# A change to a kernel

A Trainium2 kernel in raw Bass. Each change is traced through the code before it is run; then its result is given, and at the end why.

## The inputs

The reference program's inputs, by name, type and shape:

~~~text
x: float32 [16, 64, 256]
ctx_1024: float32 [16, 1601, 256]
itok_BxS2_0_2047: int32 [16, 1601]
mask_SxS2_ik0: int32 [64, 1601]
L0_xattn_in_proj_weight: float32 [768, 256]
L0_xattn_in_proj_bias: float32 [768]
L0_xattn_out_proj_weight: float32 [256, 256]
L0_xattn_out_proj_bias: float32 [256]
L0_xattn_lambda_q1: float32 [8]
L0_xattn_lambda_k1: float32 [8]
L0_xattn_lambda_q2: float32 [8]
L0_xattn_lambda_k2: float32 [8]
L0_attn_w_qkv: float32 [256, 3072]
L0_attn_w_out: float32 [1024, 256]
L0_attn_ln_g: float32 [256]
L0_attn_ln_b: float32 [256]
L0_attn_mem_beta: float32 [1, 16, 1, 1]
L0_ffn_gate_kernel: float32 [256, 16]
L0_ffn_gate_bias: float32 [16]
L0_ffn_w_gate: float32 [16, 256, 128]
L0_ffn_w_up: float32 [16, 256, 128]
L0_ffn_w_down: float32 [16, 128, 256]
L0_ffn_sw_gate: float32 [256, 256]
L0_ffn_sw_up: float32 [256, 256]
L0_ffn_sw_down: float32 [256, 256]
L1_xattn_Wq: float32 [256, 256]
L1_xattn_bq: float32 [256]
L1_xattn_Wk: float32 [256, 256]
L1_xattn_bk: float32 [256]
L1_xattn_Wv: float32 [256, 256]
L1_xattn_bv: float32 [256]
L1_xattn_Wo: float32 [256, 256]
L1_xattn_bo: float32 [256]
L1_attn_W_q: float32 [256, 256]
L1_attn_W_k: float32 [256, 256]
L1_attn_W_v: float32 [256, 256]
L1_attn_W_o: float32 [256, 256]
L1_attn_W_down_kv: float32 [256, 64]
L1_attn_W_up_k: float32 [64, 256]
L1_attn_W_up_v: float32 [64, 256]
L1_ffn_w1: float32 [1024, 256]
L1_ffn_conv_w: float32 [1024, 1, 3]
L1_ffn_conv_b: float32 [1024]
L1_ffn_w2: float32 [256, 1024]
L2_xattn_Wq: float32 [256, 256]
L2_xattn_bq: float32 [256]
L2_xattn_Wk: float32 [256, 256]
L2_xattn_bk: float32 [256]
L2_xattn_Wv: float32 [256, 256]
L2_xattn_bv: float32 [256]
L2_xattn_Wo: float32 [256, 256]
L2_xattn_bo: float32 [256]
L2_attn_gamma: float32 [256]
L2_attn_beta: float32 [256]
L2_attn_A: float32 [256]
L2_attn_W_in: float32 [256, 512]
L2_attn_b_in: float32 [512]
L2_attn_W_out: float32 [256, 256]
L2_attn_b_out: float32 [256]
L2_ffn_router_w: float32 [8, 256]
L2_ffn_expert_w1: float32 [8, 1024, 256]
L2_ffn_expert_b1: float32 [8, 1024]
L2_ffn_expert_w2: float32 [8, 256, 1024]
L2_ffn_expert_b2: float32 [8, 256]
L3_xattn_Wq: float32 [256, 256]
L3_xattn_bq: float32 [256]
L3_xattn_Wk: float32 [256, 256]
L3_xattn_bk: float32 [256]
L3_xattn_Wv: float32 [256, 256]
L3_xattn_bv: float32 [256]
L3_xattn_Wo: float32 [256, 256]
L3_xattn_bo: float32 [256]
L3_attn_W_in: float32 [1024, 256]
L3_attn_conv_w: float32 [512, 4]
L3_attn_conv_b: float32 [512]
L3_attn_W_x: float32 [48, 512]
L3_attn_W_dt: float32 [512, 16]
L3_attn_b_dt: float32 [512]
L3_attn_A_log: float32 [512, 16]
L3_attn_Dp: float32 [512]
L3_attn_W_out1: float32 [512, 1024]
L3_attn_W_out2: float32 [256, 512]
L3_ffn_ln_w: float32 [256]
L3_ffn_Wg: float32 [256, 8]
L3_ffn_bg: float32 [8]
L3_ffn_W1a: float32 [8, 256, 1024]
L3_ffn_b1a: float32 [8, 1024]
L3_ffn_W1b: float32 [8, 256, 1024]
L3_ffn_b1b: float32 [8, 1024]
L3_ffn_W2: float32 [8, 1024, 256]
L3_ffn_b2: float32 [8, 256]
~~~

## The kernel

This version passes the check below. Parts that the changes do not touch are left out, as marked.

~~~python
from contextlib import ExitStack
import numpy as np
import concourse.bass as bass
from concourse import mybir
F32 = mybir.dt.float32
BF16 = mybir.dt.bfloat16
I32 = mybir.dt.int32
U32 = mybir.dt.uint32
ALU = mybir.AluOpType
ACT = mybir.ActivationFunctionType
AX = mybir.AxisListType
P = 128
B, S, D = 16, 64, 256
T = B * S
# ... lines 15 to 24 left out
    def __init__(self, engine, sem, base=0):
        self.engine, self.sem, self.base, self.n = engine, sem, base, 0
# ... lines 27 to 40 left out
        self.psum = ctx.enter_context(nc.psum_tensor("psum_all", [P, 8, 512], F32))
# ... lines 42 to 78 left out
def normalise(env, src, transpose=True, gain=None, shift=None, rms=False, eps=1e-5, early=None):
# ... lines 80 to 82 left out
    with ExitStack() as ctx:
# ... lines 84 to 89 left out
        with nc.Block() as block:
# ... lines 91 to 128 left out
            def _(act):
# ... lines 130 to 135 left out
                for t in range(NT):
                    act.wait_ge(turned, t + 1)
                    here = slice(t * P, (t + 1) * P)
                    if not rows:
                        nc.scalar.copy(env.xt[:, :, here],
# ... lines 141 to 146 left out
def add_projected(env, o_rows, w_o, scale=1.0):
    nc = env.nc
    o_turned, o_ready, out_filled, out_free = (env.sem(n) for n in ("o_turned", "o_ready", "out_filled", "out_free"))
    with ExitStack() as ctx:
        o_t = env.sbuf("o_t", [P, DC, T], ctx=ctx)
        with nc.Block() as block:
            @block.tensor
            def _(pe):
# ... lines 155 to 161 left out
                for t in range(NT):
# ... lines 163 to 165 left out
                    for k in range(DC):
                        mm = nc.tensor.matmul(env.psum[:, 4 + t % 4, 0:D], o_t[:, k, t * P:(t + 1) * P], w_o[:, k, :],
# ... lines 168 to 170 left out
            def _(act):
                for b in range(B):
                    act.wait_ge(o_turned, b + 1)
                    nc.scalar.mul(o_t[:, :, b * S:(b + 1) * S],
# ... lines 175 to 197 left out
def add_token_rows(env, w_o, scale):
    nc = env.nc
    turned, o_ready, filled, free = (env.sem(n) for n in ("rows_turned", "rows_ready", "out_filled", "out_free"))
    with ExitStack() as ctx:
        o_t = env.sbuf("o_t", [P, DC, T], ctx=ctx)
        with nc.Block() as block:
            @block.tensor
            def _(pe):
# ... lines 206 to 212 left out
                for t in range(NT):
# ... lines 214 to 216 left out
                    for k in range(DC):
                        mm = nc.tensor.matmul(env.psum[:, 4 + t % 4, 0:D], o_t[:, k, t * P:(t + 1) * P], w_o[:, k, :],
# ... lines 219 to 221 left out
            def _(act):
                for t in range(NT):
                    act.wait_ge(turned, t + 1)
                    nc.scalar.mul(o_t[:, :, t * P:(t + 1) * P],
# ... lines 226 to 233 left out
def cross_attention(env, pre, wq, wk, wv, wo, bq, bk, bv, bo, lambdas=None, mask=None):
# ... lines 235 to 237 left out
    PAIRS, CUTS = 4, 4
    ROUNDS = PAIRS * CUTS
    W = ROUNDS * H2
    OW = S * H2
# ... lines 242 to 257 left out
    v_filled, v_ready = env.sem("v_filled"), env.sem("v_ready")
# ... lines 259 to 262 left out
    o_copied, o_turned, o_taken = env.sem("o_copied"), env.sem("o_turned"), env.sem("o_taken")
# ... lines 264 to 266 left out
    with ExitStack() as ctx:
# ... lines 268 to 287 left out
        o_t = sb("o_feature_major", [P, 4 * OW])
# ... lines 289 to 312 left out
        normalise(env, env.x, early=first_loads)
# ... lines 314 to 321 left out
        with nc.Block() as block:
            @block.sync
            def _(sp):
                sp.wait_ge(ctx_loaded, 16)
                sp.dma_start(ctx_t[:, 1, :, :], env.dram["ctx_t"][1]).then_inc(ctx_loaded, 16)
                def step(s, keys, maxima, outputs):
                    if s.at % 2 == 0 and outputs and (s.i is not None):
                        source = env.dram["ctx_t"][bass.ds(s.batch(1, 2), 1)].rearrange("o p c n -> p (o c) n")
                        sp.wait_ge(v_filled, s.batch(GV, GV))
# ... lines 331 to 351 left out
            def _(pe):
# ... lines 353 to 364 left out
                def project_values(s, g):
# ... lines 366 to 372 left out
                    mm.then_inc(v_filled, 1)
# ... lines 374 to 437 left out
                def turn_max(s, pair):
                    pe.wait_ge(nm_split, s.count(PAIRS, pair + 1))
                    if pair == 3 and s.at % 2 == 0:
                        pe.wait_ge(o_taken, s.batch(1, 1))
# ... lines 442 to 450 left out
                def turn_outputs(s, maxima):
# ... lines 452 to 454 left out
                    for g in range(4):
                        mm = nc.tensor.transpose(env.psum[0:OW, SMALL, g * P:(g + 1) * P],
                                                 o_t[:, g * OW:(g + 1) * OW], env.ident[:, :])
# ... lines 458 to 492 left out
            def _(act):
# ... lines 494 to 498 left out
                def step(s, keys, maxima, outputs):
                    for r in range(ROUNDS):
# ... lines 501 to 509 left out
                        if keys:
                            for done, c in K_ROUND.items():
                                if done + 1 == r:
                                    at, width = key_cut[c]
                                    act.wait_ge(k_rest, s.count(CUTS, 2 * CUTS + c + 1))
                                    nc.scalar.copy(k_parts[:, 1, at:at + width], k_left[:, 0:width]).then_inc(k_mid, 1)
# ... lines 516 to 522 left out
                    if outputs and s.at % 2:
                        act.wait_ge(pv_done, s.count(ROUNDS, ROUNDS))
                        nc.scalar.copy(o_t[:, :], env.psum[:, O_BANK, 0:4 * OW]).then_inc(o_copied, 1)
                run_steps(act, step)
            @block.vector
            def _(dve):
# ... lines 529 to 531 left out
                dve.sem_inc(o_taken, 1)
# ... lines 533 to 571 left out
                def take_values(s, g):
                    tiles = min(2, KT - 2 * g)
                    rows = P if tiles == 2 else LAST_KEYS
                    dve.wait_ge(v_filled, s.batch(GV, g + 1))
# ... lines 576 to 617 left out
                def take_outputs(s):
# ... lines 619 to 625 left out
                    if lambdas:
# ... lines 627 to 631 left out
                        nc.vector.tensor_tensor(out, out, o_second[:, :, :], ALU.add).then_inc(o_taken, 1)
                    else:
                        nc.vector.tensor_tensor(out, turned[0:S, :, 0:HD],
                                                inverse[0:S, :, None].to_broadcast([S, HEADS, HD]), ALU.mult
                                                ).then_inc(o_taken, 1)
# ... lines 637 to 687 left out
        return env.sbuf(name, shape, ctx=ctx)
# ... lines 689 to 919 left out
        normalise(env, env.x, transpose=False, early=early)
        normalise(env, env.xn, gain="l3f_ln_w", rms=True, eps=float(np.finfo(np.float32).eps))
    expert_ffn(env, norm, "logits", 8, 8, 1, 8, ACT.Silu, "l3f_router", "l3f_bias", "l3f_w1a", "l3f_w1b", "l3f_w2",
               ["l3f_b1a", "l3f_b1b"], "l3f_b2")
def l1_attn(env):
# ... lines 925 to 927 left out
    R = HEADS // 2
# ... lines 929 to 933 left out
    exp_done, turned, turned_taken, pv_done, o_taken, chain_s = (
        env.sem(n) for n in ("exp_done", "turned", "turned_taken", "pv_done", "o_taken", "chain"))
    with ExitStack() as ctx:
# ... lines 937 to 953 left out
        with nc.Block() as block:
# ... lines 955 to 992 left out
            def _(act):
                for n in range(4):
                    act.wait_ge(filled, n + 1)
                    nc.scalar.copy(q_t[:, n // 2, n % 2 * HALF:(n % 2 + 1) * HALF], env.bank(n)).then_inc(taken_a, 1)
                for h in range(2):
                    act.wait_ge(lat_filled, h + 1)
                    nc.scalar.copy(lat_t[:, h * HALF:(h + 1) * HALF], env.psum[0:LAT, h, :]).then_inc(lat_taken, 1)
                for n in range(4):
                    act.wait_ge(up_filled, n + 1)
                    nc.scalar.copy(k_t[:, n // 2, n % 2 * HALF:(n % 2 + 1) * HALF], env.bank(2 + n)).then_inc(up_a, 1)
# ... lines 1003 to 1014 left out
        with nc.Block() as block:
# ... lines 1016 to 1026 left out
            def _(pe):
                with pe.Fori(0, B // 2) as i:
# ... lines 1029 to 1046 left out
                    for e in range(2):
                        pe.wait_ge(turned_taken, 2 * i + e + 1)
                        pe.wait_ge(o_taken, 2 * i)
# ... lines 1050 to 1055 left out
            def _(act):
                with act.Fori(0, B // 2) as i:
# ... lines 1058 to 1061 left out
                    for e in range(2):
                        act.wait_ge(turned, 2 * i + e + 1)
                        act.wait_ge(pv_done, 2 * i)
                        nc.scalar.copy(probs_t[:, e, :, :].rearrange("p r n -> p (r n)"),
# ... lines 1066 to 1068 left out
            def _(dve):
                with dve.Fori(0, B // 2) as i:
# ... lines 1071 to 1082 left out
                    for e in range(2):
                        dve.wait_ge(exp_done, 2 * i + e + 1)
                        dve.wait_ge(o_taken, 2 * i)
                        chain(nc.vector.tensor_reduce(total[:, e, :], probs[:, e, :, :], AX.X, ALU.add))
                        chain(nc.vector.reciprocal(inverse[:, e, :], total[:, e, :]))
                    for e in range(2):
# ... lines 1089 to 1093 left out
                        nc.vector.tensor_tensor(out[:, :, 1, :], o_psum[S:P, :, HD:2 * HD],
                                                inverse[S:P, e, :, None].to_broadcast([S, R, HD]), ALU.mult
                                                ).then_inc(o_taken, 1)
# ... lines 1097 to 1099 left out
    normalise(env, env.x, transpose=False)
# ... lines 1101 to 1121 left out
        normalise(env, env.xn, gain="l2a_gamma", shift="l2a_beta")
# ... lines 1123 to 1193 left out
def l1_ffn(env):
    nc = env.nc
    normalise(env, env.x, transpose=False)
# ... lines 1197 to 1202 left out
        env.sem(n) for n in ("x_turned", "x_taken", "up_filled", "scaled", "conv_step", "conved", "h_ready",
                             "ones_ready"))
    turned, quantised, int_turned, int_taken, out_filled, added, q_chain = (
        env.sem(n) for n in ("turned", "quantised", "int_turned", "int_taken", "out_filled", "added", "quant_chain"))
    with ExitStack() as ctx:
# ... lines 1208 to 1230 left out
        with nc.Block() as block:
# ... lines 1232 to 1285 left out
            def _(act):
                for t in range(NT):
                    act.wait_ge(x_turned, t + 1)
                    nc.scalar.copy(env.xt[:, :, t * P:(t + 1) * P],
# ... lines 1290 to 1322 left out
        with nc.Block() as block:
# ... lines 1324 to 1352 left out
            def _(act):
                for t in range(NT):
# ... lines 1355 to 1357 left out
                    nc.scalar.copy(h_int_t[:, t % 2, :, :].rearrange("p f n -> p (f n)"),
# ... lines 1359 to 1385 left out
def l3_attn(env):
# ... lines 1387 to 1394 left out
    with ExitStack() as ctx:
# ... lines 1396 to 1402 left out
        with ExitStack() as inner:
# ... lines 1404 to 1414 left out
            with nc.Block() as block:
# ... lines 1416 to 1460 left out
                def _(act):
# ... lines 1462 to 1467 left out
                    for h in range(2):
                        act.wait_ge(dbl_filled, h + 1)
                        nc.scalar.copy(x_dbl[:, h * HALF:(h + 1) * HALF], env.psum[0:XD, 4 + h, :]
# ... lines 1471 to 1514 left out
        with ExitStack() as inner:
# ... lines 1516 to 1527 left out
            with nc.Block() as block:
# ... lines 1529 to 1550 left out
                def _(act):
                    act.wait_ge(zeroed, 1)
                    with act.Fori(0, N // 2) as i:
                        for e in range(2):
                            act.wait_ge(picked, i * 6 + (3 * e + 3))
                            for c in range(IC):
# ... lines 1557 to 1561 left out
                                nc.scalar.copy(decay[:, n % 2, 0:T:S], zeros[:, :]).then_inc(reset, 1)
# ... lines 1563 to 1621 left out
        with nc.Block() as block:
# ... lines 1623 to 1639 left out
            @block.tensor
            def _(pe):
                pe.wait_ge(rep_ready, IC)
                for n in range(2 * IC):
                    m, here = n // 2, slice(n % 2 * HALF, (n % 2 + 1) * HALF)
                    for k in range(IC):
                        nc.tensor.matmul(env.bank(n), d_rep[:, k, :], u[:, k, here], start=(k == 0), stop=False)
                    nc.tensor.matmul(env.bank(n), neg_a_t[C_AT:C_AT + N, m * P:(m + 1) * P], x_dbl[C_AT:C_AT + N, here],
                                     start=False, stop=True, tile_position=(C_AT, 0)).then_inc(t_filled, 1)
                pe.wait_ge(loaded, 32)
                pe.wait_ge(gated_y, IC)
                pe.wait_ge(t_taken, 2 * IC)
                for n in range(2 * IC):
                    m, here = n // 2, slice(n % 2 * HALF, (n % 2 + 1) * HALF)
                    if n >= 4:
                        pe.wait_ge(h_ready, n - 3)
                    for k in range(2 * IC):
                        mm = nc.tensor.matmul(env.bank(n % 4), w_out1[:, k, m * P:(m + 1) * P],
                                              (y if k < IC else y_t)[:, k % IC, here],
                                              start=(k == 0), stop=(k == 2 * IC - 1))
                    mm.then_inc(h_filled, 1)
                pe.wait_ge(h_ready, 2 * IC)
                for t in range(NT):
                    if t >= 4:
                        pe.wait_ge(added, t - 3)
                    for k in range(IC):
                        mm = nc.tensor.matmul(env.psum[:, 4 + t % 4, 0:D], h1[:, k, t * P:(t + 1) * P], w_out2[:, k, :],
                                              start=(k == 0), stop=(k == IC - 1))
                    mm.then_inc(out_filled, 1)
            @block.scalar
            def _(act):
                for n in range(2 * IC):
                    act.wait_ge(t_filled, n + 1)
                    nc.scalar.copy(y_t[:, n // 2, n % 2 * HALF:(n % 2 + 1) * HALF], env.bank(n)).then_inc(t_taken, 1)
                act.wait_ge(gated_y, IC)
                for n in range(2 * IC):
                    act.wait_ge(h_filled, n + 1)
                    nc.scalar.activation(h1[:, n // 2, n % 2 * HALF:(n % 2 + 1) * HALF], env.bank(n % 4), ACT.Relu
                                         ).then_inc(h_ready, 1)
def l0_attn(env):
    nc = env.nc
    normalise(env, env.x, transpose=False)
    normalise(env, env.xn, gain="l0a_gain", shift="l0a_shift")
    SEG, DH = 32, 64
    PAIRS = HEADS // 2
    HT = 2 * NT
    sem = env.sem
    (consts_loaded, w_loaded, w_out_loaded, beta_ready, cleared) = (
        sem(n) for n in ("consts_loaded", "w_loaded", "w_out_loaded", "beta_ready", "cleared"))
    (projected, feature_ready, sin_ready, cos_ready, roped, elu_ready, v_filled, v_taken, s_filled, t_filled,
     z_filled, s_taken, t_taken, shifted, exp_done, weights_s, wt_ready, pv_filled, o_taken, chain_s,
     out_filled, added) = (
        sem(n) for n in ("projected", "feature_ready", "sin_ready", "cos_ready", "roped", "elu_ready", "v_filled",
                         "v_taken", "s_filled", "t_filled", "z_filled", "s_taken", "t_taken", "shifted", "exp_done",
                         "weights_chain", "wt_ready", "pv_filled", "o_taken", "chain", "out_filled", "added"))
    with ExitStack() as ctx:
        def sb(name, shape, dtype=F32):
            return env.sbuf(name, shape, dtype, ctx)
        w = sb("w_qkv", [P, DC, 5, P])
        w_out = sb("w_out", [P, PAIRS, D])
        cos, sin, causal = sb("cos", [P, S]), sb("sin", [P, S]), sb("causal", [P, SEG])
        z_col = sb("z_col", [P, 2])
        beta, rest = sb("beta", [P, HEADS]), sb("one_minus_beta", [P, HEADS])
        roped_t, sin_part, expo, relu, elu = (sb(n, [P, 2, T]) for n in ("roped", "sin_part", "expo", "relu", "elu"))
        v = sb("v", [P, NT, P])
        local, memory = sb("local", [P, HT, SEG]), sb("memory", [P, HT, SEG])
        peak, total, inverse, m_total, m_inverse = (sb(n, [P, HT]) for n in ("peak", "total", "inverse", "m_total",
                                                                            "m_inverse"))
        weight_t = sb("weight_t", [P, HT, P])
        o_t = sb("o_t", [P, PAIRS, T])
        loads = [(cos[:, :], "rope_cos"), (sin[:, :], "rope_sin"), (causal[:, :], "causal"), (z_col[:, :], "z_col")]
        L = 10
        def banks(k, n):
            return env.psum[:, k:k + n, :].rearrange("p k n -> p (k n)")
        with nc.Block() as block:
            @block.sync
            def _(sp):
                for dst, src in loads:
                    sp.dma_start(dst, env.dram[src]).then_inc(consts_loaded, 16)
                sp.dma_start(beta[:, :], env.dram["l0a_beta"].partition_broadcast(P)).then_inc(consts_loaded, 16)
# ... lines 1720 to 1726 stand in the diff
            def _(pe):
                pe.wait_ge(consts_loaded, 16 * (len(loads) + 1))
                def project(j):
                    for h in range(2):
                        for k in range(DC):
                            mm = nc.tensor.matmul(env.bank(2 * j + h), w[:, k, j, :],
                                                  env.xt[:, k, h * HALF:(h + 1) * HALF],
                                                  start=(k == 0), stop=(k == DC - 1))
                    mm.then_inc(projected, 1)
                def project_values(c):
                    pe.wait_ge(cos_ready, c * 2 + 1)
                    for t in range(NT):
                        for k in range(DC):
                            mm = nc.tensor.matmul(env.psum[:, t // 4, t % 4 * P:(t % 4 + 1) * P],
                                                  env.xt[:, k, t * P:(t + 1) * P], w[:, k, 4, :],
                                                  start=(k == 0), stop=(k == DC - 1))
                    mm.then_inc(v_filled, 1)
                def attend(c, more):
                    pe.wait_ge(v_taken, c + 1)
                    for part, (ready, x) in enumerate(((roped, roped_t), (elu_ready, elu))):
                        pe.wait_ge(ready, c * 2 + 2)
                        if part == 1:
                            pe.wait_ge(cos_ready, c * 2 + 2)
                        for h in range(2):
                            rows = slice(DH * h, DH * h + DH)
                            for t in range(NT):
                                here = slice(t * P, (t + 1) * P)
                                mm = nc.tensor.matmul(
                                    env.psum[:, 4 * part + 2 * h + t // 4, t % 4 * P:(t % 4 + 1) * P],
                                    x[rows, 0, here], x[rows, 1, here], start=True, stop=True,
                                    tile_position=(DH * h, 0))
                        mm.then_inc((s_filled, t_filled)[part], 1)
                    pe.wait_ge(s_taken, c * 4 + 4)
                    for t in range(NT):
                        mm = nc.tensor.matmul(env.psum[:, 0, 2 * t:2 * t + 2], elu[:, 0, t * P:(t + 1) * P], z_col[:, :],
                                              start=True, stop=True)
                    mm.then_inc(z_filled, 1)
                    if more:
                        pe.wait_ge(w_loaded, c * 16 + 32)
                        project(1)
# ... lines 1767 to 1790 stand in the diff
                pe.wait_ge(o_taken, PAIRS)
                pe.wait_ge(w_out_loaded, 16)
                for t in range(NT):
                    if t >= 4:
                        pe.wait_ge(added, t - 3)
                    for k in range(PAIRS):
                        mm = nc.tensor.matmul(env.psum[:, t % 4, 0:D], o_t[:, k, t * P:(t + 1) * P], w_out[:, k, :],
                                              start=(k == 0), stop=(k == PAIRS - 1))
                    mm.then_inc(out_filled, 1)
            @block.scalar
            def _(act):
# ... lines 1802 to 1808 stand in the diff
                def take_values(c):
                    act.wait_ge(v_filled, c + 1)
                    nc.scalar.copy(v[:, :, :].rearrange("p t n -> p (t n)"), banks(0, 2)).then_inc(v_taken, 1)
                def finish(c, more):
                    act.wait_ge(shifted, c + 1)
# ... lines 1814 to 1828 stand in the diff
            @block.gpsimd
            def _(pool):
# ... lines 1831 to 1841 stand in the diff
                nc.vector.tensor_scalar(rest[:, :], beta[:, :], -1.0, 1.0, ALU.mult, ALU.add).then_inc(beta_ready, 1)
                dve.wait_ge(beta_ready, 2)
                dve.wait_ge(cleared, 2)
                with dve.Fori(0, PAIRS) as c:
                    chain = Chain(dve, chain_s, c * L)
                    def over_batches(x):
# ... lines 1848 to 1862 stand in the diff
                    dve.wait_ge(s_filled, c + 1)
                    for g in range(4):
                        rows = slice(SEG * g, SEG * g + SEG)
                        nc.vector.scalar_tensor_tensor(local[rows, :, :], s_psum[rows, :, rows], DH ** -0.5,
                                                       causal[rows, None, :].to_broadcast([SEG, HT, SEG]),
                                                       ALU.mult, ALU.add).then_inc(s_taken, 1)
                    dve.wait_ge(s_taken, 4 * c + 4)
                    chain(nc.vector.tensor_reduce(peak[:, :], local[:, :, :], AX.X, ALU.max))
                    nc.vector.tensor_tensor(local[:, :, :], local[:, :, :], peak[:, :, None].to_broadcast(full),
                                            ALU.subtract).then_inc(shifted, 1)
                    dve.wait_ge(t_filled, c + 1)
                    for g in (1, 3):
                        rows = slice(SEG * g, SEG * g + SEG)
                        nc.vector.tensor_copy(memory[rows, :, :], t_psum[rows, :, SEG * (g - 1):SEG * g]
                                              ).then_inc(t_taken, 1)
                    dve.wait_ge(t_taken, 2 * c + 2)
                    chain(nc.vector.tensor_reduce(m_total[:, :], memory[:, :, :], AX.X, ALU.add))
                    dve.wait_ge(z_filled, c + 1)
                    by_head = [P, 2, NT]
                    chain(nc.vector.scalar_tensor_tensor(m_total[:, :].rearrange("p (h t) -> p h t", h=2),
                                                         env.psum[:, 0, 0:HT].rearrange("p (t h) -> p h t", h=2), 1e-6,
                                                         m_total[:, :].rearrange("p (h t) -> p h t", h=2),
                                                         ALU.add, ALU.add))
                    chain(nc.vector.reciprocal(m_inverse[:, :], m_total[:, :]))
                    chain(nc.vector.tensor_tensor(m_inverse[:, :].rearrange("p (h t) -> p h t", h=2),
                                                  m_inverse[:, :].rearrange("p (h t) -> p h t", h=2),
                                                  beta[:, bass.ds(2 * c, 2), None].to_broadcast(by_head), ALU.mult))
                    chain(nc.vector.tensor_tensor(memory[:, :, :], memory[:, :, :],
                                                  m_inverse[:, :, None].to_broadcast(full), ALU.mult))
                    dve.wait_ge(exp_done, c + 1)
                    chain(nc.vector.tensor_reduce(total[:, :], local[:, :, :], AX.X, ALU.add))
                    chain(nc.vector.reciprocal(inverse[:, :], total[:, :]))
                    chain(nc.vector.tensor_tensor(inverse[:, :].rearrange("p (h t) -> p h t", h=2),
                                                  inverse[:, :].rearrange("p (h t) -> p h t", h=2),
                                                  rest[:, bass.ds(2 * c, 2), None].to_broadcast(by_head), ALU.mult))
                    chain(nc.vector.tensor_tensor(local[:, :, :], local[:, :, :],
                                                  inverse[:, :, None].to_broadcast(full), ALU.mult))
                    dve.wait_ge(pv_filled, c)
                    for g in range(4):
                        rows = slice(SEG * g, SEG * g + SEG)
                        nc.vector.transpose(weight_t[rows, :, rows], local[rows, :, :]).then_inc(wt_ready, 1)
                    for g in (1, 3):
                        rows, before = slice(SEG * g, SEG * g + SEG), slice(SEG * (g - 1), SEG * g)
                        nc.vector.transpose(weight_t[before, :, rows], memory[rows, :, :]).then_inc(wt_ready, 1)
                    dve.wait_ge(wt_ready, 6 * c + 6)
                    assert chain.n == L
                for t in range(NT):
                    dve.wait_ge(out_filled, t + 1)
                    nc.vector.tensor_tensor(env.x[:, t, :], env.x[:, t, :], env.psum[:, t % 4, 0:D],
                                            ALU.add).then_inc(added, 1)
def more_layouts(a, out, rows, column):
    for n in ("q", "k", "v", "o"):
        out[f"l1a_w{n}"] = rows(a[f"L1_attn_W_{n}"])
    out["l1a_down"] = rows(a["L1_attn_W_down_kv"])
    out["l1a_up_k"], out["l1a_up_v"] = a["L1_attn_W_up_k"], a["L1_attn_W_up_v"]
    out["l2a_w_in"], out["l2a_w_out"] = rows(a["L2_attn_W_in"]), rows(a["L2_attn_W_out"])
    out["l2a_gamma"], out["l2a_beta"] = column(a["L2_attn_gamma"]), column(a["L2_attn_beta"])
    out["l2a_a"], out["l2a_b_in"] = column(a["L2_attn_A"]), column(a["L2_attn_b_in"])
    out["l2a_b_out"] = a["L2_attn_b_out"]
    out["l1f_w1"], out["l1f_w2"] = rows(a["L1_ffn_w1"].T), rows(a["L1_ffn_w2"].T)
    out["l1f_conv_w"] = a["L1_ffn_conv_w"].reshape(-1, P, 3).transpose(1, 0, 2)
    out["l1f_conv_b"] = column(a["L1_ffn_conv_b"])
    w = a["L3_attn_W_x"].T
    gap = np.zeros((w.shape[0], 16), w.dtype)
    out["l3a_w_x"] = rows(np.concatenate([w[:, 0:16], gap, w[:, 16:32], gap, w[:, 32:48]], axis=1))
    out["l3a_w_in"] = rows(a["L3_attn_W_in"].T)
    out["l3a_conv_w"] = a["L3_attn_conv_w"].reshape(-1, P, 4).transpose(1, 0, 2)
    out["l3a_conv_b"] = column(a["L3_attn_conv_b"])
    out["l3a_w_dt"], out["l3a_b_dt"] = a["L3_attn_W_dt"].T, column(a["L3_attn_b_dt"])
    out["l3a_d"], out["l3a_a"] = column(a["L3_attn_Dp"]), a["L3_attn_A_log"].reshape(-1, P, 16).transpose(1, 0, 2)
    out["l3a_a_t"] = a["L3_attn_A_log"].T
    out["l3a_w_out1"], out["l3a_w_out2"] = rows(a["L3_attn_W_out1"].T), rows(a["L3_attn_W_out2"].T)
    w = a["L0_attn_w_qkv"].reshape(D, 3, 8, P)
    swapped = w.reshape(D, 3, 8, P // 2, 2)[..., ::-1].reshape(w.shape)
    five = np.stack([w[:, 0], swapped[:, 0], w[:, 1], swapped[:, 1], w[:, 2]], axis=2)
    out["l0a_w"] = five.reshape(DC, P, 8, 5, P).transpose(2, 1, 0, 3, 4)
    out["l0a_w_out"] = rows(a["L0_attn_w_out"])
    out["l0a_gain"], out["l0a_shift"] = column(a["L0_attn_ln_g"]), column(a["L0_attn_ln_b"])
    out["l0a_beta"] = a["L0_attn_mem_beta"].reshape(HEADS)
def build(nc, dram, stages=None):
    with ExitStack() as ctx:
        env = Env(nc, ctx, dram)
# ... lines 1945 to 2045 left out
~~~

## The check

Each version is built for the chip and then run in the instruction-level simulator with its race detector on. The run must end, and the outputs must be finite and agree with the reference within bounds. A version can fail by a data race, a semaphore race, a deadlock, NaN or inf, wrong values, a read of memory that it has not written, or a refusal by the build. The simulator fills memory that was never written with NaN and refuses most reads of bytes that still belong to an earlier tile. The race detector takes semaphore waits and drains, with what follows from them, as order. Queue order serves between TensorE's matmuls and transposes, except in the row-tile case below; on another engine it does not order a compute instruction's write after an earlier compute instruction's read, whatever the distance. It also counts as data races, when nothing orders them, two engines on one PSUM bank and 32-partition quadrant, reads included; two matmuls from different row tiles of one tiling mode into one bank and quadrant; and two Pool instructions in which different Q7 cores both read or both write the same 16 partitions, the cores being counted from each operand's start partition. A wait on an engine's compute instruction covers its earlier compute instructions. Most reads of SBUF or PSUM bytes last written under another tensor's name are refused, padding included.

## Change 1, to the kernel above

~~~diff
--- before.py
+++ after.py
@@ -1720,7 +1720,7 @@
                 sp.dma_start(w[:, :, :, :], env.dram["l0a_w"][0]).then_inc(w_loaded, 16)
                 sp.dma_start(w_out[:, :, :], env.dram["l0a_w_out"]).then_inc(w_out_loaded, 16)
                 with sp.Fori(0, PAIRS - 1) as c:
-                    sp.wait_ge(projected, c * 4 + 4)
+                    sp.wait_ge(v_filled, c + 1)
                     sp.dma_start(w[:, :, :, :], env.dram["l0a_w"][bass.ds(c + 1, 1)].rearrange(
                         "o p k j n -> p (o k) j n")).then_inc(w_loaded, 16)
             @block.tensor
@@ -1767,24 +1767,23 @@
                         pe.wait_ge(chain_s, c * L + 3)
                         project(0)
                         pe.wait_ge(t_taken, c * 2 + 2)
-                        project(3)
+                        project(2)
                     pe.wait_ge(wt_ready, c * 6 + 6)
                     for h in range(2):
                         for t in range(NT):
                             mm = nc.tensor.matmul(
-                                env.psum[DH * h:DH * h + DH, 4 + t // 4, t % 4 * P:(t % 4 + 1) * P],
+                                env.psum[DH * h:DH * h + DH, 6 + t // 4, t % 4 * P:(t % 4 + 1) * P],
                                 v[:, t, DH * h:DH * h + DH], weight_t[:, NT * h + t, :], start=True, stop=True,
                                 tile_position=(0, DH * h))
                     mm.then_inc(pv_filled, 1)
                     if more:
+                        pe.wait_ge(o_taken, c + 1)
+                        project(3)
                         project_values(c + 1)
-                        pe.wait_ge(o_taken, c + 1)
-                        project(2)
                 pe.wait_ge(w_loaded, 16)
-                for j in (1, 0, 3):
+                for j in (1, 0, 2, 3):
                     project(j)
                 project_values(0)
-                project(2)
                 with pe.Fori(0, PAIRS - 1) as c:
                     attend(c, more=True)
                 attend(PAIRS - 1, more=False)
@@ -1802,7 +1801,7 @@
                 act.wait_ge(consts_loaded, 16 * (len(loads) + 1))
                 nc.scalar.activation(beta[:, :], beta[:, :], ACT.Sigmoid).then_inc(beta_ready, 1)
                 def features(c, s):
-                    act.wait_ge(projected, c * 4 + (2 * s + 2))
+                    act.wait_ge(projected, c * 4 + (s + 2))
                     at_least(act, elu_ready, c * 2)
                     nc.scalar.activation(expo[:, s, :], banks(4 * s, 2), ACT.Exp)
                     nc.scalar.activation(relu[:, s, :], banks(4 * s, 2), ACT.Relu).then_inc(feature_ready, 1)
@@ -1814,15 +1813,15 @@
                     nc.scalar.activation(local[:, :, :], local[:, :, :], ACT.Exp).then_inc(exp_done, 1)
                     if more:
                         features(c + 1, 0)
+                        features(c + 1, 1)
                     pair = slice(c, c + 1) if isinstance(c, int) else bass.ds(c, 1)
                     act.wait_ge(pv_filled, c + 1)
-                    nc.scalar.copy(o_t[:, pair, :].rearrange("p o n -> p (o n)"), banks(4, 2)).then_inc(o_taken, 1)
+                    nc.scalar.copy(o_t[:, pair, :].rearrange("p o n -> p (o n)"), banks(6, 2)).then_inc(o_taken, 1)
                     if more:
                         take_values(c + 1)
-                        features(c + 1, 1)
                 features(0, 0)
+                features(0, 1)
                 take_values(0)
-                features(0, 1)
                 with act.Fori(0, PAIRS - 1) as c:
                     finish(c, more=True)
                 finish(PAIRS - 1, more=False)
@@ -1831,11 +1830,10 @@
                 nc.gpsimd.memset(weight_t[:, :, :], 0.0).then_inc(cleared, 1)
                 nc.gpsimd.memset(memory[:, :, :], 0.0).then_inc(cleared, 1)
                 with pool.Fori(0, PAIRS) as c:
-                    for s in range(2):
-                        pool.wait_ge(sin_ready, 2 * c + s + 1)
-                        pool.wait_ge(cos_ready, 2 * c + s + 1)
-                        nc.gpsimd.tensor_tensor(roped_t[:, s, :], roped_t[:, s, :], sin_part[:, s, :], ALU.add
-                                                ).then_inc(roped, 1)
+                    pool.wait_ge(sin_ready, 2 * c + 1)
+                    pool.wait_ge(cos_ready, 2 * c + 1)
+                    nc.gpsimd.tensor_tensor(roped_t[:, 0, :], roped_t[:, 0, :], sin_part[:, 0, :], ALU.add
+                                            ).then_inc(roped, 1)
             @block.vector
             def _(dve):
                 dve.wait_ge(beta_ready, 1)
@@ -1848,15 +1846,24 @@
                         return x.rearrange("p (b s) -> p b s", s=S)
                     def table(x):
                         return x[:, None, :].to_broadcast([P, B, S])
-                    for s in range(2):
-                        dve.wait_ge(projected, 4 * c + 2 * s + 1)
+                    def times_sin(s):
+                        dve.wait_ge(projected, 4 * c + (4 if s else 1))
                         nc.vector.tensor_tensor(over_batches(sin_part[:, s, :]), over_batches(banks(4 * s + 2, 2)),
                                                 table(sin), ALU.mult).then_inc(sin_ready, 1)
+                    def times_cos(s):
                         dve.wait_ge(feature_ready, 2 * c + s + 1)
                         nc.vector.tensor_tensor(over_batches(roped_t[:, s, :]), over_batches(banks(4 * s, 2)),
                                                 table(cos), ALU.mult).then_inc(cos_ready, 1)
                         nc.vector.scalar_tensor_tensor(elu[:, s, :], expo[:, s, :], 1.0, relu[:, s, :],
                                                        ALU.min, ALU.add).then_inc(elu_ready, 1)
+                    times_sin(0)
+                    times_cos(0)
+                    times_cos(1)
+                    times_sin(1)
+                    dve.wait_ge(sin_ready, 2 * c + 2)
+                    dve.wait_ge(cos_ready, 2 * c + 2)
+                    nc.vector.tensor_tensor(roped_t[:, 1, :], roped_t[:, 1, :], sin_part[:, 1, :], ALU.add
+                                            ).then_inc(roped, 1)
                     full = [P, HT, SEG]
                     s_psum = banks(0, 4).rearrange("p (r n) -> p r n", n=P)
                     t_psum = banks(4, 4).rearrange("p (r n) -> p r n", n=P)
~~~

### Trace

1. Hunks in order.
   - SP: the wait before reloading `w` moves from `projected` to `v_filled, c + 1`.
   - PE `attend`: `project(2)` (banks 4-5) replaces `project(3)` before the PV matmuls. PV moves from banks 4-5 to 6-7. After PV come the `o_taken` wait, `project(3)` (banks 6-7) and `project_values` (banks 0-1).
   - PE prologue: order 1, 0, 2, 3, then values.
   - ACT `features`: waits `projected` at `4c+s+2`.
   - ACT `finish`: both feature calls precede the PV wait, and the copy reads `banks(6, 2)`. The ACT prologue is reordered alike.
   - Pool: keeps only the s=0 rope add.
   - DVE: order becomes sin(0), cos(0), cos(1), sin(1), then the s=1 rope add, incrementing `roped`.

2. SP reload of `w`. Could a matmul still be reading `w` when the DMA lands? For c=0 the wait is `v_filled` ≥ 1, incremented by the last matmul of `project_values(0)`. In the prologue that follows `project(1)`, `(0)`, `(2)`, `(3)`. In `attend(c)`, `project(3)` then `project_values(c + 1)` are last, so `v_filled` = c+2 covers all five slices of c+1. The TensorE page of the Trainium skill states that MATMULs complete in program order, so the increment stands for them all. The last trip, c=PAIRS-2, needs PAIRS-1 of PAIRS increments. `w_loaded` reaches 32 for c=0, the value `attend(0)` awaits.

3. `projected` counts. New order per head pair: j=1 gives 4c+1, j=0 gives 4c+2, j=2 gives 4c+3, j=3 gives 4c+4. `times_sin(0)` reads banks 2-3 and waits 4c+1 (j=1). `features(c,0)` reads banks 0-1 and waits 4c+2 (j=0). `features(c,1)` reads banks 4-5 and waits 4c+3 (j=2). `times_sin(1)` reads banks 6-7 and waits 4c+4 (j=3). Each count names its producer.

4. Start-up order. PE runs 1, 0, 2, 3 without a wait between, then `project_values(0)` waits `cos_ready` ≥ 1. ACT does `features(0,0)` and `features(0,1)` on counts 2 and 3. DVE does sin(0), then cos(0) on `feature_ready` ≥ 1, giving `cos_ready` 1. PE continues, `v_filled` = 1, and `take_values(0)` gives `v_taken` = 1. Nothing blocks.

5. Middle trip c: is there a cycle? PE issues projects 1, 0, 2 after `s_taken`, `chain_s` and `t_taken`, then waits `wt_ready` 6c+6. DVE reaches its transposes needing `exp_done` c+1, which ACT issues before its features. ACT then needs `projected` 4c+6 and 4c+7, both issued before PV. PE does PV. ACT awaits `pv_filled` c+1, copies, and makes `o_taken` c+1. PE then runs `project(3)` and waits `cos_ready` 2c+3. DVE in trip c+1 has sin(0) at 4c+5 and cos(0) on `feature_ready` 2c+3, both available. cos(1) uses `feature_ready` 2c+4, also already given, and sin(1) uses 4c+8 from `project(3)`. `take_values(c+1)` gets `v_filled` c+2. No link points back. In the final trip `more=False` drops the projections and their waits together.

6. Banks 6-7. Writers in turn: `project(3)`, t matmuls with h=1, PV, `project(3)`.
   - Before the t matmuls, DVE's sin(1) must have read. PE's part 0 waits `roped` ≥ 2c+2, which includes the DVE add behind `dve.wait_ge(sin_ready, 2 * c + 2)`.
   - Before PV, DVE's memory copies must be done. `t_taken` 2c+2 covers this with `more`. Without it, `wt_ready` 6c+6 does, since DVE passed `dve.wait_ge(t_taken, 2 * c + 2)` before transposing.
   - Before `project(3)`, ACT's copy must be done, and `pe.wait_ge(o_taken, c + 1)` stands directly ahead.
   - The t matmuls here use row tile 64 and PV uses row 0. They are separated by `t_filled`, DVE, then `t_taken`/`wt_ready`, so the row-tile warning has no overlap to act on. PV's two column halves fall in different quadrants.

7. Banks 4-5. `project(2)` follows `t_taken` 2c+2, so DVE has left them. ACT reads for Exp and Relu, then DVE cos(1) waits `feature_ready` 2c+2, so the two do not read together. ACT may read 4-5 while PE writes PV to 6-7, which are other banks. The next t matmuls wait `cos_ready` 2c+2 in `if part == 1`.

8. Banks 0-1. `project(0)` follows `chain_s` cL+3, the third chained step, which is the one reading bank 0 for z. `project_values` writes after `cos_ready` 2c+1, and cos(0) itself follows ACT's Relu. cos(1), possibly still running, is in 4-5. The next score matmuls wait `v_taken` c+1. For banks 2-3, sin(0) precedes the DVE add that `roped` counts.

9. The s=1 rope add on DVE. Same-engine read-after-write needs a semaphore, as the VectorE page of the Trainium skill warns. The waits on `sin_ready` 2c+2 and `cos_ready` 2c+2 supply it for `sin_part[:, 1]` and `roped_t[:, 1]`. The operands are SBUF F32 starting at partition 0. Pool touches only index 0, guarded by 2c+1 on both semaphores; these are the s=0 increments because sin(0) and cos(0) still come first.

10. `roped` is now incremented by Pool and by DVE. Can the wait at 2c+2 be met by the wrong pair? Each engine adds one per trip. A c+1 increment from either needs DVE trip c+1, which lies behind `dve.wait_ge(s_filled, c + 1)`, and that follows PE's wait at 2c+2. So the value requires both trip-c increments, in either order.

11. Reuse of SBUF between trips. In DVE trip c+1, `roped_t` and `sin_part` are rewritten after `s_filled` c+1, which lies behind `roped`, so Pool's and DVE's old reads are covered. `elu` is rewritten after `z_filled` c+1, which PE issues after both the t and z matmuls. `features(c+1,1)`, now earlier, rewrites `expo[:,1]` and `relu[:,1]` under `at_least(act, elu_ready, c*2)`, that is 2(c+1). The body of `at_least` is left out, but its use is unchanged, and ACT also passed `shifted` c+1, which DVE issues after `s_filled`, itself behind `roped` and the trip's add. That makes the cos(1) product complete. For the `elu` op, queued before that add, DVE's later awaited increments cover earlier instructions. `v` is rewritten by `take_values(c+1)` after `pv_filled` c+1.

12. The tail. `o_taken` PAIRS precedes the output matmuls on banks 0-3, whose last readers came before `wt_ready`. `chain` still counts ten, matching `assert chain.n == L`. The arithmetic is unchanged: q is roped on Pool, k on DVE.

13. Weighing. No fault was found. The riskiest new access is PV into banks 6-7, next to `project(3)` in the same banks. It closes by `pe.wait_ge(o_taken, c + 1)` afterwards and by `wt_ready`/`t_taken` beforehand. The remaining doubt is `roped` having two incrementing engines, which step 10 closes. The forecast is that it passes.

Verdict before the run: it passes the check (chance of passing: 90 in 100).

### Result

The version passed the check.

## Why change 1 passed

A near version failed with a data race:

~~~text
RaceCondition: Single-core race (core 0)
WRITE(w_qkv_133) without proper synchronization with prior op READ(w_qkv_133) which is PE instruction #17723, but this WRITE is only synchronized with PE instructions through #17712. The current op is SDMA packets on HWDGE queue of SP (qSPDynamicHW) engines 0,1,2,3,4,5,6,7,8,9,10,11,12,13,14,15 (#424 on engine 0).
Prior Instruction I-9271 :  PE Matmult out=[dt.float32@psum_all_set+640:[[4096, 128], [1, 128]]] in=[dt.float32@w_qkv_133_set+512:[[1280, 128], [1, 128]], dt.float32@x_normed_T_3_set+640:[[2048, 128], [1, 128]]] start_tensor_calc=True stop_tensor_calc=False tile_size=(128, 128) tile_position=(0, 0) 
[cut]
~~~

From that version to this one:

~~~diff
--- before.py
+++ after.py
@@ -1721,5 +1721,5 @@
                 sp.dma_start(w_out[:, :, :], env.dram["l0a_w_out"]).then_inc(w_out_loaded, 16)
                 with sp.Fori(0, PAIRS - 1) as c:
-                    sp.wait_ge(projected, c * 4 + 4)
+                    sp.wait_ge(v_filled, c + 1)
                     sp.dma_start(w[:, :, :, :], env.dram["l0a_w"][bass.ds(c + 1, 1)].rearrange(
                         "o p k j n -> p (o k) j n")).then_inc(w_loaded, 16)
~~~

The rule, from the message: a DMA write must be ordered after every earlier read of the bytes it overwrites. Here that write is the DMA reloading `w`.

Change 1 moves `project(2)`, until then the last group, ahead of `project_values` in the prologue and in `attend`, so that `project(3)` is the last projection and `project_values` comes after it. The count `projected` = 4c+4 then comes from `project(3)`, while `project_values` has yet to read `w[:, k, 4, :]`. The SP wait `sp.wait_ge(v_filled, c + 1)` follows the last value matmul, so all five slices have been read; the TensorE page says MATMULs complete in program order.

The near version kept `sp.wait_ge(projected, c * 4 + 4)`. Its message names the WRITE as an SP-queue DMA into `w_qkv_133` and the READ as a PE Matmult at offset +512, which is 4·128: slice j=4. Output +640 is bank 1, column 128, hence t=5, k=0, a `project_values` matmul. The WRITE was synchronized with PE only through #17712. The read #17723 is 11 later, and t=5, k=0 is the eleventh value matmul, so #17712 is likely the last of `project(3)`.

The kernel before the change could use the `projected` wait: there `project(2)` came last, after `project_values`, so 4c+4 covered the value reads. The near version on a chip: not run.

The trace in hindsight. The forecast was right. Step 2 decided it: it ties `v_filled` to the last matmul of `project_values` and counts PAIRS-1 of PAIRS increments for the last trip, which recounts correctly, as does `w_loaded` at 32. It shows that the new wait suffices, though not that the old one would fail. The pass settles, for the simulator only, the doubt step 13 named about `roped` being incremented by two engines. Step 11 leaned partly on the left-out body of `at_least`, but added printed waits (`shifted`, `s_filled`, `roped`).

To carry over. When matmul groups are reordered, recheck each wait that lets a DMA overwrite their weights: the counted increment must follow the last matmul reading that buffer, including groups that count on another semaphore.
